# A change to a kernel

A Trainium2 kernel in Tile for eight cores. Each change is traced through the code before it is run; then its result is given, and at the end why.

## The inputs

From the reference program:

~~~python
kernel_name = 'mk_xattn_seq_d1_seqx_r2_b31990'
~~~

The reference program's inputs, by name, type and shape, before any split over the cores:

~~~text
x: bfloat16 [4, 2048, 512]
ctx_768: bfloat16 [4, 77, 384]
L0_xattn_W_text: bfloat16 [512, 512]
L0_xattn_b_text: bfloat16 [512]
L0_xattn_W_audio: bfloat16 [384, 512]
L0_xattn_b_audio: bfloat16 [512]
L0_xattn_W_out: bfloat16 [512, 512]
L0_xattn_b_out: bfloat16 [512]
L0_xattn_g1: bfloat16 [512]
L0_xattn_beta1: bfloat16 [512]
L0_xattn_g2: bfloat16 [512]
L0_xattn_beta2: bfloat16 [512]
L0_xattn_g_out: bfloat16 [512]
L0_xattn_beta_out: bfloat16 [512]
~~~

## The kernel

This version passes the check below.

~~~python
import numpy as np
from concourse import mybir
from concourse.libnrt import get_dma_mask_from_physical, PhysicalAddress
from concourse.replica_groups import logical_to_physical_core_id
ET = mybir.EngineType
ALU = mybir.AluOpType
ACTF = mybir.ActivationFunctionType
AX = mybir.AxisListType
BF = mybir.dt.bfloat16
F32 = mybir.dt.float32
XP = [(0, 1), (1, 1), (2, 2), (4, 2), (6, 2)]
NT = 8
HALVES = range(2)
S = 77
EPS = 1e-5
SCALE = float(1.0 / np.sqrt(np.float32(512)))
GROUPS = [[(1, 2, 3), (4, 5, 6, 7)]] * 4 + [[(1, 2, 3, 4, 5, 6, 7)]] * 4
ORDER = """
warm_mm_512:P warm_mm_512:P warm_mm_256:P warm_mm_256:P ctxT_mm:P warm_mm_512:P ctxT_ev:A xT_mm_0:P vba_mm:P aT_0:P
vba_ev:A aT_1:P xT_ev_0:A aT_2:P warm_mm_256:P warm_mm_256:P vvT:D vr_mm:P mu:P t_mm01_0:P vr_ev:D d:D gg:G
t_mm23_0:P dsq:A m0:G xT_mm_1:P tT_ev_0:D b2:P q:P xT_ev_1:A var:P rk1:A sq_0:D t_mm01_1:P rk2:A b3:D mc:D b4:G
sa_0:P vs_mm:P vw_mm_0:P va_0:D vs_ev:A t_mm23_1:P r1a_0:A gbb:D m:D sc_0:P r1b_0:A c:P tT_ev_1:A vw_mm_1:P u_0:D
cr:D xT_mm_2:P sq_1:A s2_0:D vw_mm_2:P mx_0:D b5:P xT_ev_2:D ex_0:A vw_mm_3:P b6:D xT_mm_3:P b7:D vw_ev:D dg_0:A
eq_0:G eT_mm_0:P sc_1:P eT_ev_0:A res_0:P xT_ev_3:A va_1:D h_mm_0:P r1a_1:A t_mm01_2:P bn_0:D r1b_1:A t_mm23_2:P
ag_0:D s2_1:D t_mm01_3:P r2a_0:G tT_ev_2:A mx_1:D r2b_0:G y1h0_0:D xT_mm_4:P ex_1:A t_mm23_3:P sq_2:D yah0_0:A
dg_1:D eT_mm_1:P y1h1_0:D sc_2:P y2h0_0:G eT_ev_1:A res_1:P eq_1:A xT_ev_4:D tT_ev_3:A h_mm_1:P va_2:D xT_mm_5:P
yah1_0:D r1a_2:A bn_1:D t_mm01_4:P y2h1_0:G r1b_2:A sq_3:A s2_2:D t_mm23_4:P ag_1:D mx_2:D r2a_1:A y1_1:D sc_3:P
ex_2:A r2b_1:A dg_2:A eT_mm_2:P va_3:D xT_mm_6:P ya_1:D tT_ev_4:A res_2:P eT_ev_2:D y2_1:D r1a_3:A h_mm_2:P sq_4:A
xT_ev_5:D bn_2:D eq_2:A r1b_3:A sc_4:P xT_ev_6:A s2_3:D t_mm01_5:P ag_2:D mx_3:D r2a_2:A va_4:D ex_3:A t_mm23_5:P
y1_2:D r1a_4:A r2b_2:A eT_mm_3:P xT_mm_7:P eq_3:A dg_3:D r1b_4:A eT_ev_3:A ya_2:D tT_ev_5:A res_3:P s2_4:D h_mm_3:P
y2_2:D t_mm01_6:P sq_5:A mx_4:D bn_3:D ex_4:A sc_5:P ag_3:D dg_4:A eT_mm_4:P t_mm23_6:P y1_3:D r2a_3:A eT_ev_4:A
r2b_3:A res_4:P xT_ev_7:A va_5:D h_mm_4:P ya_3:D eq_4:A r1a_5:A y2_3:D t_mm01_7:P tT_ev_6:A bn_4:D t_mm23_7:P
r1b_5:A sq_6:A s2_5:D ag_4:D mx_5:D r2a_4:A y1_4:D sc_6:P ex_5:A r2b_4:A dg_5:A eT_mm_5:P va_6:D ya_4:D eq_5:A
r1a_6:A res_5:P eT_ev_5:D y2_4:D r1b_6:A h_mm_5:P tT_ev_7:A s2_6:D bn_5:D sq_7:A ag_5:D mx_6:D sc_7:P r2a_5:A y1_5:D
ex_6:A r2b_5:A dg_6:A va_7:D eT_mm_6:P ya_5:D r1a_7:A eT_ev_6:D res_6:P eq_6:A y2_5:D r1b_7:A h_mm_6:P s2_7:D bn_6:D
ag_6:D mx_7:D r2a_6:A y1_6:D ex_7:A r2b_6:A dg_7:A eT_mm_7:P ya_6:D eT_ev_7:A res_7:P y2_6:D h_mm_7:P eq_7:D bn_7:D
ag_7:D y1_7:D r2a_7:A r2b_7:A ya_7:D y2_7:D
""".split()
def input_shard_spec():
    return {
        "x": (("core_a", "core_b"), "hbm", None),
        "ctx_768": (("core_a", "core_b"), None, None),
    }
def kernel(tc, ins, outs):
    nc = tc.nc
    out = outs[0]
    xv = ins["x"][:, :, :].rearrange("a (p j) d -> p (a j) d", p=128)
    ov = out[:, :, :].rearrange("b (h p j) d -> p (b h) j d", h=2, p=128)
    def vec(name):
        return ins["L0_xattn_" + name]
    with (
        tc.sbuf_pool(name="const", bufs=1) as cp,
        tc.sbuf_pool(name="work", bufs=NT) as wp,
        tc.psum_pool(name="ps_x", bufs=2) as ps_x,
        tc.psum_pool(name="ps_t", bufs=2) as ps_t,
        tc.psum_pool(name="ps_s", bufs=2) as ps_s,
        tc.psum_pool(name="ps_h", bufs=2) as ps_h,
        tc.manual_schedule(engines={ET.PE, ET.Activation, ET.DVE, ET.Pool, ET.SP}),
    ):
        ident = cp.tile([128, 128], BF, name="ident")
        nc.vector.memset(ident[:], 1.0)
        nc.gpsimd.affine_select(ident[:], ident[:], pattern=[[-1, 128]], base=0, channel_multiplier=1, compare_op=ALU.is_equal, fill=0.0)
        warm = cp.tile([128, 512], BF, name="warm")
        nc.vector.memset(warm[:], 0.0)
        inv = cp.tile([128, 128], BF, name="inv")
        nc.vector.memset(inv[:], 1.0 / 512)
        ones = cp.tile([128, 128], BF, name="ones")
        nc.vector.memset(ones[:], 1.0)
        epst = cp.tile([128, 1], F32, name="epst")
        nc.vector.memset(epst[:], EPS)
        mhalf = cp.tile([128, 1], F32, name="mhalf")
        nc.vector.memset(mhalf[:], -0.5)
        m = cp.tile([128, 4, 80], BF, name="m")
        nc.vector.memset(m[:, :, 77:78], 1.0 / 512)
        nc.vector.memset(m[:, :, 78:79], -1.0 / 512)
        bmx = cp.tile([128, S], BF, name="bmx")
        ctx = cp.tile([S, 384], BF, name="ctx")
        wa = [cp.tile([128, 512], BF, name=f"wa{c}") for c in range(3)]
        wt = [cp.tile([128, 2, 512], BF, name=f"wt{c}") for c in range(2)]
        wo = cp.tile([128, 4, 512], BF, name="wo")
        vba = cp.tile([4, 128], BF, name="vba")
        vr = cp.tile([12, 128], BF, name="vr")
        vs = cp.tile([4, 128], BF, name="vs")
        bo = cp.tile([S, 512], BF, name="bo")
        gob = cp.tile([128, 2, 512], BF, name="gob")
        xp = [cp.tile([128, n, 512], BF, name=f"x{i}") for i, (_, n) in enumerate(XP)]
        def load_x(i):
            j, n = XP[i]
            nc.sync.dma_start(out=xp[i][:], in_=xv[:, j : j + n, :])
        def rows(name):
            return vec(name)[:].rearrange("(c p) -> c p", c=4)
        nc.sync.dma_start(out=ctx[:], in_=ins["ctx_768"][0, :, :])
        load_x(0)
        for c in range(3):
            nc.sync.dma_start(out=wa[c][:], in_=vec("W_audio")[c * 128 : (c + 1) * 128, :])
        for c in range(2):
            nc.sync.dma_start(out=wt[c][:], in_=vec("W_text")[c * 256 : (c + 1) * 256, :].rearrange("(c p) h -> p c h", p=128))
        load_x(1)
        nc.sync.dma_start(out=wo[:], in_=vec("W_out")[:, :].rearrange("(c p) h -> p c h", p=128))
        load_x(2)
        nc.sync.dma_start(out=bo[:], in_=vec("b_out")[None, :].broadcast_to([S, 512]))
        for i, n in enumerate(("g_out", "beta_out")):
            nc.sync.dma_start(out=gob[:, i, :], in_=vec(n)[None, :].broadcast_to([128, 512]))
        for i in range(3, len(XP)):
            load_x(i)
        nc.gpsimd.dma_start(out=vba[:], in_=rows("b_audio"))
        for t, i, n in ((vr, 0, "g1"), (vr, 1, "g2"), (vr, 2, "b_text"), (vs, 0, "beta1")):
            nc.gpsimd.dma_start(out=t[4 * i : 4 * i + 4, :], in_=rows(n))
        nc.scalar.preload_act_table_set("natural_log_exp_and_others")
        def W(c, lo=0, hi=512):
            return wt[c // 2][:, c % 2, lo:hi]
        x_of = {j + q: xp[i][:, q, :] for i, (j, n) in enumerate(XP) for q in range(n)}
        mine = [[cp.tile([128, 256], BF, name=f"mine{j}{h}") for h in HALVES] if j == 0 else cp.tile([128, 512], BF, name=f"mine{j}") for j in range(NT)]
        recv = [[cp.tile([128, 7, 256], BF, name=f"recv{j}{h}") for h in HALVES] for j in range(NT)]
        T = [dict() for _ in range(NT)]
        def work(j, name, shape, dt):
            T[j][name] = wp.tile(shape, dt, name=name)
            return T[j][name][:]
        def ps(pool, name, dt=F32):
            return pool.tile([128, 512 if dt == F32 else 1024], dt, name=name)
        def eng(e):
            return {"D": nc.vector, "G": nc.gpsimd}[e]
        def copy(e, dst, src):
            (nc.scalar.copy if e == "A" else nc.vector.tensor_copy)(dst, src)
        def mm(dst, lhsT, rhs, first=False, last=False):
            nc.tensor.matmul(dst, lhsT, rhs, start=first, stop=last, skip_group_check=True)
        def ln(dst, var, bias):
            nc.scalar.activation(dst, var, ACTF.Ln, bias=bias)
        def exph(dst, src):
            nc.scalar.activation(dst, src, ACTF.Exp, scale=-0.5)
        def blk(t, n=128):
            return t[:].rearrange("p (k s) -> p k s", k=4)[:, :, :n]
        ctxT = cp.tile([128, 3, S], BF, name="ctxT")
        baT = cp.tile([128, 4], BF, name="baT")
        vvT = cp.tile([128, 4, S], BF, name="vvT")
        d = cp.tile([128, 4, S], BF, name="d")
        dsq = cp.tile([128, 4, S], BF, name="dsq")
        m0 = cp.tile([128, 4, S], BF, name="m0")
        mc = cp.tile([128, 4, S], BF, name="mc")
        vT = cp.tile([128, 4, 4], BF, name="vT")
        gg = cp.tile([128, 4], F32, name="gg")
        ggm = cp.tile([128, 4], BF, name="ggm")
        bg = cp.tile([128, 4], BF, name="bg")
        bgf = cp.tile([128, 4], F32, name="bgf")
        rk = cp.tile([128, S], F32, name="rk")
        cr = cp.tile([128, S], F32, name="cr")
        vw = cp.tile([S, 512], BF, name="vw")
        bm = cp.tile([128, 1], F32, name="bm")
        bc = cp.tile([128, 4], F32, name="bc")
        bsq = cp.tile([128, 4], BF, name="bsq")
        bcn = cp.tile([128, 4], BF, name="bcn")
        epsb = cp.tile([128, 1], F32, name="epsb")
        P = {}
        def col(v, k):
            return v[:, k : k + 1].broadcast_to([128, 128])
        def wide(v, n=S):
            return v.unsqueeze(2).broadcast_to([128, 4, n])
        def rep(v):
            return v.unsqueeze(1).broadcast_to([128, 4, S])
        def ctxT_mm(e):
            P["ctx"] = ps(ps_x, "xT_ps", BF)
            for c in range(3):
                nc.tensor.transpose(P["ctx"][:, c * 128 : c * 128 + S], ctx[:, c * 128 : (c + 1) * 128], ident[:S, :S])
        def ctxT_ev(e):
            copy(e, ctxT[:], P["ctx"][:, :384].rearrange("p (c s) -> p c s", c=3)[:, :, :S])
        def aT(c, e):
            if c == 0:
                P["a"] = ps(ps_t, "t_ps")
            for k in range(4):
                mm(P["a"][:, k * 128 : k * 128 + S], wa[c][:, k * 128 : (k + 1) * 128], ctxT[:, c, :], c == 0 and k == 0, c == 2 and k == 3)
        def vba_mm(e):
            P["ba"] = ps(ps_x, "xT_ps", BF)
            nc.tensor.transpose(P["ba"][:, :4], vba[:], ident[:4, :4])
        def vba_ev(e):
            copy(e, baT[:], P["ba"][:, :4])
        def vvT_(e):
            nc.vector.tensor_tensor(vvT[:], blk(P["a"], S), wide(baT[:]), ALU.add)
        def mu(e):
            P["mq"] = ps(ps_s, "small")
            for k in range(4):
                mm(P["mq"][:, :S], inv[:], vvT[:, k, :], k == 0, k == 3)
        def d_(e):
            nc.vector.tensor_tensor(d[:], vvT[:], rep(P["mq"][:, :S]), ALU.subtract)
        def cols(name, src, k, n):
            def mm_(e):
                P[name] = ps(ps_x, "xT_ps", BF)
                nc.tensor.transpose(P[name][:, : 4 * n], src[:], ident[: 4 * n, : 4 * n])
            def ev_(e):
                copy(e, vT[:, k : k + n].rearrange("p a b -> p (a b)"), P[name][:, : 4 * n])
            return mm_, ev_
        vr_mm, vr_ev = cols("vr", vr, 0, 3)
        vs_mm, vs_ev = cols("vs", vs, 3, 1)
        def gg_(e):
            if e == "G":
                nc.gpsimd.tensor_tensor(gg[:], vT[:, 0], vT[:, 1], ALU.mult)
                nc.gpsimd.tensor_scalar(gg[:], gg[:], SCALE, None, ALU.mult)
                nc.gpsimd.tensor_scalar(ggm[:], gg[:], 1.0 / 512, None, ALU.mult)
            else:
                nc.vector.scalar_tensor_tensor(gg[:], vT[:, 0], SCALE, vT[:, 1], ALU.mult, ALU.mult)
                nc.vector.tensor_scalar(ggm[:], gg[:], 1.0 / 512, None, ALU.mult)
        def gbb(e):
            if e == "G":
                nc.gpsimd.tensor_tensor(bgf[:], vT[:, 3], vT[:, 1], ALU.mult)
                nc.gpsimd.tensor_scalar(bg[:], bgf[:], SCALE, None, ALU.mult)
            else:
                nc.vector.scalar_tensor_tensor(bg[:], vT[:, 3], SCALE, vT[:, 1], ALU.mult, ALU.mult)
        def dsq_(e):
            nc.scalar.activation(dsq[:], d[:], ACTF.Square)
        def q(e):
            for k in range(4):
                mm(P["mq"][:, 128 : 128 + S], col(ggm, k), d[:, k, :], False, k == 3)
        def m0_(e):
            eng(e).tensor_tensor(m0[:], d[:], wide(gg[:]), ALU.mult)
        def var(e):
            P["kv"] = ps(ps_h, "h_ps")
            for k in range(4):
                mm(P["kv"][:, :S], inv[:], dsq[:, k, :], k == 0, k == 3)
        def rk1(e):
            ln(rk[:], P["kv"][:, :S], epst[:])
        def rk2(e):
            exph(rk[:], rk[:])
        def mc_(e):
            nc.vector.tensor_tensor(mc[:], m0[:], rep(P["mq"][:, 128 : 128 + S]), ALU.subtract)
        def c(e):
            for k in range(4):
                mm(P["kv"][:, 128 : 128 + S], col(bg, k), d[:, k, :], False, k == 3)
        def cr_(e):
            nc.vector.tensor_tensor(cr[:], P["kv"][:, 128 : 128 + S], rk[:], ALU.mult)
        def m_(e):
            eng(e).tensor_tensor(m[:, :, :S], mc[:], rep(rk[:]), ALU.mult)
        def vw_mm(k, e):
            if k == 0:
                P["vw"] = ps(ps_h, "h_ps")
            mm(P["vw"][:S], vvT[:, k, :], wo[:, k, :], k == 0, k == 3)
        def vw_ev(e):
            nc.vector.tensor_tensor(vw[:], P["vw"][:S], bo[:], ALU.add)
        def b2(e):
            P["b"] = ps(ps_t, "t_ps")
            for k in range(4):
                mm(P["b"][:, :1], inv[:], vT[:, 2, k : k + 1], k == 0)
        def b3(e):
            nc.vector.tensor_copy(bm[:], P["b"][:, :1])
        def b4(e):
            nc.gpsimd.tensor_scalar(bc[:], vT[:, 2], bm[:], None, ALU.subtract)
            nc.gpsimd.tensor_scalar(m[:, :, 79], bc[:], 2.0 / 512, None, ALU.mult)
            nc.gpsimd.tensor_tensor(bsq[:], bc[:], bc[:], ALU.mult)
            nc.gpsimd.tensor_scalar(bcn[:], bc[:], 1.0 / 128, None, ALU.mult)
        def b5(e):
            for k in range(4):
                mm(P["b"][:, 4:5], inv[:], bsq[:, k : k + 1])
            for k in range(4):
                mm(P["b"][:, 128 : 128 + S], col(bcn, k), m[:, k, :S], False, k == 3)
        def b6(e):
            copy(e, bmx[:], P["b"][:, 128 : 128 + S])
        def b7(e):
            if e == "A":
                nc.scalar.activation(epsb[:], P["b"][:, 4:5], ACTF.Identity, bias=epst[:])
            else:
                nc.vector.tensor_scalar(epsb[:], P["b"][:, 4:5], EPS, None, ALU.add)
        def xT_mm(j, e):
            T[j]["xT_ps"] = ps(ps_x, "xT_ps", BF)
            for c in range(4):
                nc.tensor.transpose(T[j]["xT_ps"][:, c * 128 : (c + 1) * 128], x_of[j][:, c * 128 : (c + 1) * 128], ident[:])
        def xT_ev(j, e):
            copy(e, work(j, "xT", [128, 512], BF), T[j]["xT_ps"][:, :512])
        def t_mm(j, c):
            for k in range(4):
                mm(blk(T[j]["t"])[:, k], W(c, k * 128, (k + 1) * 128), blk(T[j]["xT"])[:, c], c == 0 and k == 0, c == 3 and k == 3)
        def t_mm01(j, e):
            T[j]["t"] = ps(ps_t, "t_ps")
            t_mm(j, 0)
            t_mm(j, 1)
        def t_mm23(j, e):
            t_mm(j, 2)
            t_mm(j, 3)
        def tT_ev(j, e):
            t = work(j, "tT", [128, 512], BF)
            if j == 0:
                nc.vector.tensor_tensor(t.rearrange("p (k s) -> p k s", k=4), blk(T[j]["t"]), wide(vT[:, 2], 128), ALU.add)
            else:
                copy(e, t, T[j]["t"][:])
        def sq(j, e):
            t = work(j, "sq", [128, 512], BF)
            if e == "A":
                nc.scalar.activation(t, T[j]["tT"][:], ACTF.Square)
            else:
                eng(e).tensor_tensor(t, T[j]["tT"][:], T[j]["tT"][:], ALU.mult)
        def sq_sum(j, last):
            for k in range(4):
                mm(T[j]["sm"][:, 79:80], blk(T[j]["sq"])[:, k], inv[:, :1], False, last and k == 3)
        def sa(j, e):
            T[j]["sm"] = ps(ps_s, "small")
            for k in range(4):
                mm(T[j]["sm"][:, 77:79], blk(T[j]["tT"])[:, k], m[:, k, 77:79], k == 0)
            sq_sum(j, False)
        def sc(j, e):
            if j == 0:
                for k in range(4):
                    mm(T[j]["sm"][:, :S], blk(T[j]["tT"])[:, k], mc[:, k, :S], False, k == 3)
            else:
                T[j]["sm"] = ps(ps_s, "small")
                mm(T[j]["sm"][:, :S], ones[:], bmx[:], True)
                for k in range(4):
                    mm(T[j]["sm"][:, :80], blk(T[j]["tT"])[:, k], m[:, k, :])
                sq_sum(j, True)
        def va(j, e):
            sm = T[j]["sm"]
            nc.vector.tensor_scalar(work(j, "r", [128, 1], F32), sm[:, 77:78], sm[:, 78:79], sm[:, 79:80], ALU.mult, ALU.add)
        def add(dst, x, y):
            (nc.gpsimd.tensor_scalar(dst, x, y, None, ALU.add) if isinstance(y, float) else nc.gpsimd.tensor_tensor(dst, x, y, ALU.add))
        def rs_a(e, dst, var, eps):
            if e == "A":
                ln(dst, var, epst[:] if isinstance(eps, float) else eps)
            else:
                add(dst, var, eps)
        def rs_b(e, dst):
            if e == "A":
                exph(dst, dst)
            else:
                nc.gpsimd.tensor_tensor(dst, dst, mhalf[:], ALU.pow)
        def r1a(j, e):
            rs_a(e, T[j]["r"][:], T[j]["r"][:], epsb[:] if j else EPS)
        def r1b(j, e):
            rs_b(e, T[j]["r"][:])
        def u(j, e):
            nc.vector.tensor_tensor(work(j, "u", [128, S], F32), T[j]["sm"][:, :S], rk[:], ALU.mult)
        def s2(j, e):
            src = T[j]["sm"][:, :S] if j else T[j]["u"][:]
            nc.vector.scalar_tensor_tensor(work(j, "s2", [128, S], F32), src, T[j]["r"][:], cr[:], ALU.mult, ALU.add)
        def mx(j, e):
            nc.vector.tensor_reduce(work(j, "nmax", [128, 1], F32), T[j]["s2"][:], AX.X, ALU.max, negate=True)
        def ex(j, e):
            nc.scalar.activation(work(j, "e", [128, S], BF), T[j]["s2"][:], ACTF.Exp, bias=T[j]["nmax"][:], accum_out=work(j, "esum", [128, 1], F32))
        def eT_mm(j, e):
            T[j]["eT_ps"] = T[j]["sm"][:S, 256:320].bitcast(BF)
            nc.tensor.transpose(T[j]["eT_ps"], T[j]["e"][:], ident[:])
        def eT_ev(j, e):
            copy(e, work(j, "eT", [S, 128], BF), T[j]["eT_ps"])
        def dg(j, e):
            t = work(j, "dg", [128, 128], BF)
            if e == "A":
                nc.scalar.activation(t, ident[:], ACTF.Copy, scale=T[j]["esum"][:])
            else:
                eng(e).tensor_scalar(t, ident[:], T[j]["esum"][:], None, ALU.mult)
        def eq(j, e):
            t = work(j, "eq", [128, 1], F32)
            if e == "A":
                nc.scalar.activation(t, T[j]["esum"][:], ACTF.Square, scale=float(EPS**0.5))
            else:
                eng(e).tensor_scalar(t, T[j]["esum"][:], T[j]["esum"][:], EPS, ALU.mult, ALU.mult)
        def res(j, e):
            T[j]["h"] = ps(ps_h, "h_ps")
            mm(T[j]["h"][:], T[j]["dg"][:], x_of[j], True)
        def h_mm(j, e):
            mm(T[j]["h"][:], T[j]["eT"][:], vw[:], False, True)
        def bn(j, e):
            nc.vector.bn_stats(work(j, "bst", [128, 6], F32), T[j]["h"][:])
        def ag(j, e):
            nc.vector.bn_aggr(work(j, "bmv", [128, 2], F32), T[j]["bst"][:])
        def r2a(j, e):
            rs_a(e, work(j, "ro", [128, 1], F32), T[j]["bmv"][:, 1:2], T[j]["eq"][:])
        def r2b(j, e):
            rs_b(e, T[j]["ro"][:])
        def nm(j, e):
            nc.vector.scalar_tensor_tensor(work(j, "nm", [128, 1], F32), T[j]["bmv"][:, 0:1], -1.0, T[j]["ro"][:], ALU.mult, ALU.mult)
        def z(j, e):
            nc.scalar.activation(work(j, "z", [128, 512], BF), T[j]["h"][:], ACTF.Identity, bias=T[j]["nm"][:], scale=T[j]["ro"][:])
        def zg(j, e):
            eng(e).tensor_tensor(work(j, "ya", [128, 512], BF), T[j]["z"][:], gob[:, 0, :], ALU.mult)
        def cols_of(t, h):
            return t[:] if h is None else t[:, 256 * h : 256 * h + 256]
        def y1(j, e, h=None):
            if "z" not in T[j]:
                work(j, "z", [128, 512], BF)
            nc.vector.scalar_tensor_tensor(cols_of(T[j]["z"], h), cols_of(T[j]["h"], h), T[j]["bmv"][:, 0:1], cols_of(gob[:, 0], h), ALU.subtract, ALU.mult)
        def ya(j, e, h=None):
            if "ya" not in T[j]:
                work(j, "ya", [128, 512], BF)
            dst, src = cols_of(T[j]["ya"], h), cols_of(T[j]["z"], h)
            if e == "A":
                nc.scalar.activation(dst, src, ACTF.Copy, scale=T[j]["ro"][:])
            else:
                nc.vector.tensor_scalar(dst, src, T[j]["ro"][:], None, ALU.mult)
        def y2(j, e, h=None):
            eng(e).tensor_tensor((mine[j] if h is None else mine[j][h])[:], cols_of(T[j]["ya"], h), cols_of(gob[:, 1], h), ALU.add)
        o = y2
        def half(f, h):
            return lambda j, e: f(j, e, h)
        y1h0, y1h1, yah0, yah1, y2h0, y2h1 = (half(f, h) for f in (y1, ya, y2) for h in range(2))
        def half_of(j, h):
            return mine[j][h][:] if j == 0 else mine[j][:, 256 * h : 256 * h + 256]
        def sem(j, h, k):
            return cc.sems[2 * sum(map(len, GROUPS[:j])) + h * len(GROUPS[j]) + k]
        def send_all():
            for arm in tc.SwitchCoreId([ET.Pool, ET.SP], n=256):
                me = arm.logical % 8
                mask = {}
                for r in range(1, 8):
                    src = PhysicalAddress.from_phys(logical_to_physical_core_id(arm.logical - me + r, arm.node_id_4))
                    dst = PhysicalAddress.from_phys(logical_to_physical_core_id(arm.logical - me, arm.node_id_4))
                    mask[r] = get_dma_mask_from_physical(src.phys, dst.phys)
                if me == 0:
                    cc.wait_entry_barrier(synchronizes=[])
                    for j in range(NT):
                        for h in HALVES:
                            for k, g in enumerate(GROUPS[j]):
                                cc.wait_inc(sem(j, h, k), sum(mask[r].bit_count() for r in g), acquire=[recv[j][h][:, g[0] - 1 : g[-1], :]])
                for j in range(NT):
                    for f, jj, e in late:
                        if jj == j:
                            f(j, e)
                    for h in HALVES:
                        if me:
                            k = [me in g for g in GROUPS[j]].index(True)
                            cc.remote_dma(
                                recv[j][h][:, me - 1, :], half_of(j, h), remote_sem=sem(j, h, k),
                                pid=dst.pnc, routing_id=dst.rid, dma_engine_mask=mask[me],
                            )
                            continue
                        for k, g in enumerate(GROUPS[j]):
                            if j == 0 and h == 0:
                                nc.sync.dma_start(out=ov[:, 0, j, 256 * k : 256 * k + 256], in_=mine[j][k][:])
                            elif h == k == 0:
                                nc.sync.dma_start(out=ov[:, 0, j, :], in_=mine[j][:])
                            nc.sync.dma_start(out=ov[:, g[0] : g[-1] + 1, j, 256 * h : 256 * h + 256], in_=recv[j][h][:, g[0] - 1 : g[-1], :])
        P["warm"] = ps(ps_h, "h_ps")
        def warm_mm(n, e):
            mm(P["warm"][:, :n], warm[:, :128], warm[:, :n], True, True)
        with tc.collective(
            replica_groups=[list(range(8))], shared_outs=[t[:] for l in recv for t in l], sems=2 * sum(map(len, GROUPS))
        ) as cc:
            late = []
            steps = dict(locals())
            for s in ORDER:
                name, e = s.split(":")
                name, _, j = name.rpartition("_") if name.rpartition("_")[2].isdigit() else (name, "", "")
                f = steps[name + "_"] if name + "_" in steps else steps[name]
                if e == "G" and name == "y2":
                    late.append((f, int(j), e))
                elif j:
                    f(int(j), e)
                else:
                    f(e)
            send_all()
~~~

## The check

Each version is built for the chip and then run in the instruction-level simulator with its race detector on. The run must end, and the outputs must be finite and agree with the reference within bounds. A version can fail by a data race, a semaphore race, a deadlock, NaN or inf, wrong values, a read of memory that it has not written, or a refusal by the build. The simulator fills memory that was never written with NaN and refuses most reads of bytes that still belong to an earlier tile. Tile gives a tile its slot at its first write; tiles of one tag take their slots in the order in which the code first writes them, while other ready work may be reordered; a deadlock over slots is found when the kernel is built. The race detector takes semaphore waits and drains, with what follows from them, as order. Queue order serves between TensorE's matmuls and transposes, except in the row-tile case below; on another engine it does not order a compute instruction's write after an earlier compute instruction's read, whatever the distance. It also counts as data races, when nothing orders them, two engines on one PSUM bank and 32-partition quadrant, reads included; two matmuls from different row tiles of one tiling mode into one bank and quadrant; and two Pool instructions in which different Q7 cores both read or both write the same 16 partitions, the cores being counted from each operand's start partition. A wait on an engine's compute instruction covers its earlier compute instructions. Most reads of SBUF or PSUM bytes last written under another tensor's name are refused, padding included.

## Change 1, to the kernel above

~~~diff
--- before.py
+++ after.py
@@ -406,10 +406,10 @@
                             for k, g in enumerate(GROUPS[j]):
                                 cc.wait_inc(sem(j, h, k), sum(mask[r].bit_count() for r in g), acquire=[recv[j][h][:, g[0] - 1 : g[-1], :]])
                 for j in range(NT):
-                    for f, jj, e in late:
-                        if jj == j:
-                            f(j, e)
                     for h in HALVES:
+                        for name, f, jj, e in late:
+                            if jj == j and h == (name == "y2h1"):
+                                f(j, e)
                         if me:
                             k = [me in g for g in GROUPS[j]].index(True)
                             cc.remote_dma(
@@ -435,8 +435,8 @@
                 name, e = s.split(":")
                 name, _, j = name.rpartition("_") if name.rpartition("_")[2].isdigit() else (name, "", "")
                 f = steps[name + "_"] if name + "_" in steps else steps[name]
-                if e == "G" and name == "y2":
-                    late.append((f, int(j), e))
+                if e == "G" and name in ("y2", "y2h0", "y2h1"):
+                    late.append((name, f, int(j), e))
                 elif j:
                     f(int(j), e)
                 else:
~~~

### Trace

1. Hunk one, in `send_all`: the loop over `late` moves from once per `j` to once per `(j, h)`, unpacks four fields, and filters with `h == (name == "y2h1")`. It touches the emission point of Pool adds that write `mine[j]` or `mine[j][h]`. Hunk two, in the ORDER loop: the deferral test widens from `y2` to `y2`, `y2h0`, `y2h1`, and the tuple gains `name`. No shape, PSUM bank, semaphore index or pool tag changes.

2. Which ORDER entries are now deferred? Every `y2_1` to `y2_7` carries `:D`, so none of them matched before or match now. `y2h0_0:G` and `y2h1_0:G` match. `late` was therefore empty, and now holds exactly two entries: `("y2h0", f, 0, "G")` and `("y2h1", f, 0, "G")`.

3. Does the name parse hold? `"y2h0_0".rpartition("_")` gives `y2h0` and `0`. `steps["y2h0"]` is the lambda from `half(f, h)`, captured by `dict(locals())`. `name`, `f` and `e` in `send_all` become locals of that function and are not otherwise used there. This closes.

4. Does the filter choose the right half? For `y2h0`, `name == "y2h1"` is False, so it runs at `h == 0`. For `y2h1` it is True, equal to 1, so it runs at `h == 1`. Each entry runs once per arm, at `j == 0`.

5. Is the moved instruction legal where it lands? It is `nc.gpsimd.tensor_tensor` over `ya`, `gob` and `mine`, all SBUF bf16, on Pool, and the arm lists `[ET.Pool, ET.SP]`. The Trainium skill's PSUM page bars GpSimd from PSUM only, and no operand lies there.

6. Inputs of the moved adds: `yah0_0:A` writes `ya[:, 0:256]` and `yah1_0:D` writes `ya[:, 256:512]`, both emitted in the ORDER loop before `send_all()`. `work` tags have `NT` = 8 slots and eight tiles, so the slot of `ya` for `j` 0 is not reused. `gob` is loaded early. The sources are sound at the later point.

7. Arm with `me` = 1, `j` = 0. At `h` = 0 the add writes `mine[0][0]`, then `cc.remote_dma` reads `half_of(0, 0)`, which is `mine[0][0]`. At `h` = 1 the add writes `mine[0][1]`, then the second remote DMA reads it. At `j` = 4 and `j` = 7 nothing in `late` matches, and `mine[j]` was written by DVE. The sending side writes before it reads.

8. Arm with `me` = 0, waits first. The `wait_inc` calls precede the adds. Could they hang? The senders' adds and remote DMAs use their own core's `mine`, never core 0's, so core 0 being later with its add does not hold them. `sem(j, h, k)` and the mask counts are unchanged.

9. Arm with `me` = 0, `j` = 0, `h` = 0, by hand. The late loop emits only `y2h0`, writing `mine[0][0]`. `GROUPS[0]` is `[(1, 2, 3), (4, 5, 6, 7)]`, so `k` runs over 0 and 1. The condition is `if j == 0 and h == 0:` and its body reads `in_=mine[j][k][:]`, indexed by `k`, not `h`. At `k` = 0 the store reads `mine[0][0]`, just written. At `k` = 1 the store to `ov[:, 0, 0, 256:512]` reads `mine[0][1]`.

10. Who has written `mine[0][1]` by then? It is `cp.tile([128, 256], BF, name="mine01")`, and its only writer is `y2h1`. That call has been removed from the ORDER loop and is emitted at `h` = 1, after both stores. A dependency tracker following the written order sees the read first; the later add can only become a write after that read.

11. Does a later pass restore it? At `h` = 1 the first condition fails, and `elif h == k == 0` is false for `h` = 1. Columns 256:512 of that block are never stored again. Core 0 thus takes 128 x 256 bf16 elements from a tile that nothing on it has written.

12. Remaining places: `j` = 1 to 7 on core 0 store `mine[j]`, whose DVE writers stay in ORDER; `recv` stores are unchanged.

13. Weighing: the only fault is the `k` = 1 store of `mine[0][1]` ahead of `y2h1` on core 0. It lies in program order, so every schedule meets it. The unwritten read comes before any NaN could be seen in the output, so the forecast is a refused read of never-written memory.

Verdict before the run: it reads memory that it has not written, or goes out of bounds (chance of passing: 3 in 100).

### Result

The version read memory that it had not written, or went out of bounds.

~~~text
concourse.bass_interp.WorkerFailure: Worker process crashed during simulation: 1 (exit code 1)
Worker 1 raised RuntimeError: Attempt to read data for sbuf tensor mine01_170 (id: 32) accessed memory that's uninitialized
~~~

## Trying a fix

Steps 9 to 11 found this: `mine01_170` is `mine[0][1]`, stored by core 0 before `y2h1`; worker 1 is not shown to mean core 1. The repair stores each half in its own `h` pass, after its deferred add, and only once.

~~~diff
--- before.py
+++ after.py
@@ -419,6 +419,6 @@
                             continue
                         for k, g in enumerate(GROUPS[j]):
-                            if j == 0 and h == 0:
-                                nc.sync.dma_start(out=ov[:, 0, j, 256 * k : 256 * k + 256], in_=mine[j][k][:])
+                            if j == 0 and k == 0:
+                                nc.sync.dma_start(out=ov[:, 0, j, 256 * h : 256 * h + 256], in_=mine[j][h][:])
                             elif h == k == 0:
                                 nc.sync.dma_start(out=ov[:, 0, j, :], in_=mine[j][:])
~~~

Core 0 now stores `mine[0][h]` once per half, at `k` = 0, directly after the add that writes it; both column halves are still covered. Rows with `j` above 0 still reach the `elif`. The remaining risk is a second fault hidden in a sending arm, but there each add already precedes its remote DMA. Counts and space totals do not change, so a pass is likely. Chance of passing: 86 in 100.

The patched version passed the check.

The pass confirms that the reordered half stores on core 0 satisfy the check. It does not show which core worker 1 simulated, and the patched version was not run on a chip. The patch cures the fault: each half now leaves in the pass that computes it, and both column ranges are still stored once. The store of `mine[0][1]` is now also written after both `recv` stores of `h` = 0, where it used to come after the first of them only. Both hunks of the change stay whole, and the printed code shows no other place to mend.

## Why change 1 failed

The deciding rule is the check's refusal of a read of memory that was never written. A store written ahead of the tile's only writer has no earlier write to wait for. Before the change both half adds ran in the ORDER loop, ahead of `send_all()`, so either half could be stored at `h == 0`.

A chip would be harmed: by the code, columns 256:512 of that block go out before they are computed and are never stored again. No chip run is shown.

The trace in hindsight. Steps 9 and 10 decided it, and step 11's count holds: 128 x 256 elements, with no later store of those columns.

Step 8's doubt about a hang closes on a firmer fact than the one it gave: `cc.wait_inc` by default only declares a count and holds no engine, so the adds placed after it on core 0 are not held by it. Step 12 names no second fault, and the run of the patched version showed none.

To carry over. When a producer is moved into a per-half loop, check in every arm which index its consumers use: here one arm stored both halves on the first trip, by `k` rather than `h`.
